# A change to a kernel

A Trainium2 kernel in raw Bass. Each change is traced through the code before it is run; then its result is given, and at the end why.

## The inputs

The reference program's inputs, by name, type and shape:

~~~text
x: float32 [64, 128, 128]
ctx_512: float32 [64, 120, 64]
L0_xattn_Wq: float32 [128, 128]
L0_xattn_Wkv: float32 [256, 64]
L0_xattn_Wo: float32 [128, 128]
L0_ffn_Wr: float32 [8, 128]
L0_ffn_br: float32 [8]
L0_ffn_W1: float32 [8, 512, 128]
L0_ffn_b1: float32 [8, 512]
L0_ffn_W2: float32 [8, 128, 512]
L0_ffn_b2: float32 [8, 128]
L1_xattn_ln1_g: float32 [128]
L1_xattn_ln1_b: float32 [128]
L1_xattn_ln2_g: float32 [128]
L1_xattn_ln2_b: float32 [128]
L1_xattn_a1_wq: float32 [16, 128, 32]
L1_xattn_a1_wk: float32 [16, 128, 32]
L1_xattn_a1_wv: float32 [16, 128, 32]
L1_xattn_a1_li1_w: float32 [512, 128]
L1_xattn_a1_li1_b: float32 [128]
L1_xattn_a1_lnx_g: float32 [128]
L1_xattn_a1_lnx_b: float32 [128]
L1_xattn_a1_lny_g: float32 [128]
L1_xattn_a1_lny_b: float32 [128]
L1_xattn_a1_ln3_g: float32 [128]
L1_xattn_a1_ln3_b: float32 [128]
L1_xattn_a1_li2_w: float32 [128, 512]
L1_xattn_a1_li2_b: float32 [512]
L1_xattn_a1_li3_w: float32 [512, 128]
L1_xattn_a1_li3_b: float32 [128]
L1_xattn_a2_wq: float32 [16, 128, 32]
L1_xattn_a2_wk: float32 [16, 64, 32]
L1_xattn_a2_wv: float32 [16, 64, 32]
L1_xattn_a2_li1_w: float32 [512, 128]
L1_xattn_a2_li1_b: float32 [128]
L1_xattn_a2_lnx_g: float32 [128]
L1_xattn_a2_lnx_b: float32 [128]
L1_xattn_a2_lny_g: float32 [64]
L1_xattn_a2_lny_b: float32 [64]
L1_xattn_a2_ln3_g: float32 [128]
L1_xattn_a2_ln3_b: float32 [128]
L1_xattn_a2_li2_w: float32 [128, 512]
L1_xattn_a2_li2_b: float32 [512]
L1_xattn_a2_li3_w: float32 [512, 128]
L1_xattn_a2_li3_b: float32 [128]
L1_ffn_router_w: float32 [128, 64]
L1_ffn_w1: float32 [64, 128, 128]
L1_ffn_w2: float32 [64, 64, 128]
~~~

## The kernel

This version passes the check below. Parts that the changes do not touch are left out, as marked.

~~~python
import concourse.bass as bass
from concourse import mybir
from contextlib import ExitStack
F32 = mybir.dt.float32
BF16 = mybir.dt.bfloat16
I32 = mybir.dt.int32
U32 = mybir.dt.uint32
ALU = mybir.AluOpType
ACT = mybir.ActivationFunctionType
AX = mybir.AxisListType
P = 128
TOK = 128
# ... lines 13 to 20 left out
E1, TOPK, CAP, I1 = 64, 4, 128, 64
# ... lines 22 to 31 left out
        return Unit(self.base, self.i, self.per, self.r + d)
def build_program(nc, t, out, NB=64):
    NTOK = NB * TOK
    TILES0 = NB + E0
    PAD0 = NTOK
    REGION0 = NTOK + P
    SLOTS0 = E0 * REGION0 + TILES0 * P
    SLOTS1 = E1 * CAP
    CROWS = TOPK * NTOK
    xs_d = nc.dram_tensor("xs_d", (SLOTS0, P), F32).ap()
    y0_d = nc.dram_tensor("y0_d", (NTOK, P), F32).ap()
    list0_d = nc.dram_tensor("list0_d", (SLOTS0, 1), I32).ap()
    xs1_d = nc.dram_tensor("xs1_d", (SLOTS1, P + 2), F32).ap()
    c_d = nc.dram_tensor("c_d", (CROWS, P), F32).ap()
    y127_d = nc.dram_tensor("y127_d", (E1, P), F32).ap()
    ctx = ExitStack()
    with ctx:
        def sb(name, shape, dt=F32):
            return ctx.enter_context(nc.sbuf_tensor(name, shape, dt))
        def sem(name):
            return ctx.enter_context(nc.semaphore(name))
        xres = sb("xres", [P, NB, P])
        ctx_all = sb("ctx_all", [CTX, NB + 1, LAT])
        ctx_sb = ctx_all[:, 1:NB + 1, :]
        pover = sb("pover", [P, NB, E1])
        big = sb("big", [P, 12288])
        W1X = 512 + 4 + P
        w1x0 = big[:, 0:E0 * W1X].rearrange("p (e f) -> p e f", e=E0)
        w2T0 = big[:, E0 * W1X:E0 * W1X + 4096].rearrange("p (e c d) -> p e c d", e=E0, c=4)
        w1S = big[:, 9248:9248 + 4 * W1X].rearrange("p (a f) -> p a f", a=4)
        w1_1 = big[:, 0:8192].rearrange("p (e f) -> p e f", e=E1)
        w2_1 = big[:, 8192:12288].rearrange("p (e h) -> p e h", e=E1 // 2)
        cst = sb("cst", [P, CST_WIDTH - 512])
        cst_i = sb("cst_i", [P, CSTI_WIDTH], I32)
        ident = cst[:, 0:128]
        ones32 = cst[:, 128:160]
        iota64 = cst[:, 160:224]
        slot0 = cst[:, 224:232]
        kmask = cst[:, 232:236]
        neghalf = cst[:, 236:237]
        tilenum = cst[0:1, 238:238 + TILES0]
        dimcol = cst[:, 318:446].rearrange("p (g m) -> p g m", g=NG)
        kone = cst[:, 446:450]
        qmask = cst[:, 450:452]
        padlist0 = cst_i[:, 0:128]
        padlist1 = cst_i[:, 128:256]
        tokid = cst_i[:, 256:264]
# ... lines 79 to 85 stand in the diff
        wkvT0 = big[0:LAT, 10496:10496 + 2 * P]
        woT0 = big[:, 10752:10752 + 2 * P]
        wrT0 = sb("wrT0", [P, E0])
        br0 = sb("br0", [P, E0])
        rw1 = sb("rw1", [P, E1])
        wq, wk, wv, li1, li2, li3 = ([sb(f"{n}{a}", [P, 512]) for a in (1, 2)]
                                     for n in ("wq", "wk", "wv", "li1", "li2", "li3"))
        b2c = [sb(f"b2c{a}", [P, 4]) for a in (1, 2)]
        li1b, li3b, g_ln, b_ln = ([sb(f"{n}{a}", [P, P]) for a in (1, 2)]
                                  for n in ("li1b", "li3b", "g_ln", "b_ln"))
        cols = sb("cols", [P, 2, 6])
        qT = sb("qT", [P, 2, 512])
        kbd = sb("kbd", [P, NG, 512])
        v_all = sb("vS", [P, VSLOT + 4 * VGROUP])
        vS = v_all[:, 0:1024].rearrange("p (a w) -> p a w", a=2)
        prob = sb("prob", [P, 2, 512])
        pT = sb("pT", [P, 2, 512])
        pTm = sb("pTm", [P, 2, 512])
        rd = sb("rd", [P, HEADS])
        rdx = sb("rdx", [P, 2 * P])
        rS = sb("rS", [P, 512])
        oT = sb("oT", [P, 2, 512])
        zS = sb("zS", [P, P])
        zT = sb("zT", [P, P])
        cstat = sb("cstat", [CTX, NB, 2])
        crs = sb("crs", [CTX, NB])
        yT = sb("yT", [P, P])
        cT = yT[0:LAT, 0:CTX]
        c2T = yT[:, 0:CTX]
        denT = sb("denT", [P, 512])
        yb = sb("yb", [P, 2, P])
        tmp = sb("tmp", [P, P])
        xx = sb("xx", [P, P])
        shared = sb("shared", [P, 1024])
        xxb = shared[:, 0:512].rearrange("p (u d) -> p u d", d=P)
        hT = shared[:, 512:1024]
        xo = sb("xo", [P, P])
        ss = sb("ss", [P, 2, P])
        ssa = sb("ssa", [P, P])
        ssb = zeros
        xp = sb("xp", [P, 2, P])
        z3 = sb("z3", [P, P])
        z3T = sb("z3T", [P, P])
        xnS = sb("xnS", [P, 2, P])
        xnT = sb("xnT", [P, P])
        st_h, st_x, st_c, st_3, st_n = (sb(n, [P, 10]) for n in
                                        ("st_h", "st_x", "st_c", "st_3", "st_n"))
# ... lines 133 to 180 left out
        xnR = big[:, 11008:11008 + 8 * P].rearrange("p (u d) -> p u d", d=P)
# ... lines 182 to 197 left out
        cb = [big[:, 512 * k:512 * k + 512] for k in range(RC)]
        csum2 = prob
        acc, acc2, outS = (big[:, 512 * RC + P * RC * k:512 * RC + P * RC * (k + 1)]
                           .rearrange("p (b d) -> p b d", d=P) for k in range(3))
        core = ctx.enter_context(nc.psum_tensor("core", [P, 4, 512], F32))
# ... lines 203 to 213 left out
        s_made = sem("s_made")
        s_init = sem("s_init")
        s_c0 = sem("s_c0")
# ... lines 217 to 264 left out
        s_wS = sem("s_wS")
# ... lines 266 to 274 left out
        s_w1 = sem("s_w1")
        s_xpay = sem("s_xpay")
        s_init1 = sem("s_init1")
# ... lines 278 to 288 left out
        class Work:
            def __init__(self, i, per, off, first, a, base):
# ... lines 291 to 293 left out
                self.batch = i * 2 + first
# ... lines 295 to 340 left out
        def _(sp):
# ... lines 342 to 353 left out
            sp.dma_start(br0[:, :], t["br0"].partition_broadcast(P)).then_inc(s_load0, 16)
            def load_rest():
                sp.dma_start(xres[:, FIRST:NB, :], x_v[:, FIRST:NB, :]).then_inc(s_x[1], 16)
                sp.dma_start(ctx_sb[:, FIRST:NB, :], c_v[:, FIRST:NB, :]).then_inc(s_x[1], 16)
            def load_matrices(a):
                for n, dst in (("wq", wq), ("wk", wk), ("wv", wv), ("li1", li1), ("li2", li2),
                               ("li3", li3), ("b2c", b2c)):
                    rows = LAT if (a == 1 and n in ("wk", "wv")) else P
                    sp.dma_start(dst[a][0:rows, :], t[f"{n}{a}"]).then_inc(s_load, 16)
                    if rows == LAT:
                        sp.dma_start(dst[a][LAT:P, :], t[f"{n}{a}"]).then_inc(s_load, 16)
            def load_vectors(a):
                for n, dst in (("li1b", li1b), ("li3b", li3b), ("g_ln", g_ln), ("b_ln", b_ln)):
                    sp.dma_start(dst[a][:, :], t[f"{n}{a}"].partition_broadcast(P)).then_inc(s_load, 16)
                for k, n in enumerate(("lnxg", "lnxb", "lnyg", "lnyb", "ln3g", "ln3b")):
                    rows = LAT if (a == 1 and n.startswith("lny")) else P
                    sp.dma_start(cols[0:rows, a, k:k + 1], t[f"{n}{a}"]).then_inc(s_load, 16)
                    if rows == LAT:
                        sp.dma_start(cols[LAT:P, a, k:k + 1], t[f"{n}{a}"]).then_inc(s_load, 16)
            def start_lists():
                sp.wait_ge(s_const, 80)
                sp.wait_ge(s_made, 5)
                rows = SLOTS0 // P
                list0_rows = list0_d.rearrange("(r q) o -> r (q o)", q=P)
                for at in range(0, rows, P):
                    n = min(P, rows - at)
                    sp.dma_start(list0_rows[at:at + n, :], padlist0[0:n, :]).then_inc(s_init, 16)
            xs1_v = xs1_d.rearrange("(p e) c -> p e c", e=E1)
            xs1_4 = xs1_d.rearrange("(p a e) c -> p a (e c)", a=E1 // 4, e=4)
            def start_rows1(k):
                sp.dma_start(xs1_4[:, 2 * k:2 * k + 2, :], rows1_4.unsqueeze(1).to_broadcast([P, 2, 4 * (P + 2)]))\
                    .then_inc(s_init1, 16)
            def load_experts0(k):
                if k < 8:
                    e = slice(k, k + 1)
                    sp.dma_start(w1x0[:, e, 0:512], t["w1T0"][:, e, :]).then_inc(s_ffnw, 16)
                    sp.dma_start(w2T0[:, e, :, :], t["w2T0"][:, e, :, :]).then_inc(s_ffnw, 16)
                else:
                    sp.dma_start(w1x0[:, :, 512:516], t["b10"]).then_inc(s_ffnw, 16)
                    sp.dma_start(w1x0[:, :, 516:W1X], t["b20"].partition_broadcast(P)).then_inc(s_ffnw, 16)
            c_rows = c_d.rearrange("(n p a) d -> n p (a d)", p=P, a=4)
            n_c = CROWS // (4 * P)
            def half_a(at):
                u = at(0)
                if u and u.batch == 0:
                    load_rest()
                    start_lists()
# ... lines 401 to 406 stand in the diff
                    load_vectors((u.batch - 12) // 4)
                if u and 18 <= u.batch < 34 and u.batch % 2 == 0:
                    start_rows1((u.batch - 18) // 2)
                if u and 36 <= u.batch <= 52 and u.batch % 2 == 0:
                    load_experts0((u.batch - 36) // 2)
            pipeline_a(sp, half_a)
            sp.wait_ge(s_filled, 1)
            for e in range(E0):
                at = sp.value_load(filled_i[0:1, e:e + 1], min_val=0, max_val=E0 * REGION0)
                n = 9 if e == E0 - 1 else 1
                sp.dma_start(xs_d[bass.ds(at, n * P), :].rearrange("(p a) d -> p a d", a=n),
                             zeros[:, :].unsqueeze(1).to_broadcast([P, n, P])).then_inc(s_pad, 16)
            for s in range(8):
                sp.wait_ge(s_sc[s], SC)
            sp.wait_ge(s_map, 1)
            sp.wait_ge(s_pad, 16 * E0)
            def tile_ids(i, k, more):
                j = i * RING + k
                at = sp.value_load(base_i[0:1, bass.ds(j, 1)], min_val=0, max_val=SLOTS0 - P)
                if positive(n := i * 32):
                    sp.wait_ge(s_ids[k], n)
                    sp.nop(nofuse=True)
                sp.dma_start(ids[:, j:j + 1], list0_d[bass.ds(at, P), :]).then_inc(s_ids[k], 16)
                if positive(n := j + 1 - RING):
                    sp.wait_ge(s_gt, n)
                    sp.nop(nofuse=True)
                sp.dma_start(xg[:, k, :], xs_d[bass.ds(at, P), :]).then_inc(s_ids[k], 16)
            ring_rounds(sp, TILES0, tile_ids, lambda last: None)
# ... lines 435 to 441 stand in the diff
                    if positive(n := y.b(1, -1)):
                        sp.wait_ge(s_x2, n)
# ... lines 444 to 461 stand in the diff
            def load_rows1(j):
                if positive(n := j // RING - 1):
                    sp.wait_ge(s_ysc[j % RING], SC + 16 * (TILES0 // RING + n))
                    sp.nop(nofuse=True)
                sp.dma_start(xg1[j % LOADS], xs1_v[:, j, :]).then_inc(s_rows[j % LOADS], 16)
            for j in range(LOADS):
                load_rows1(j)
            def store_last(i, k, more):
                sp.wait_ge(s_yl, i * RING + k + 1)
                sp.nop(nofuse=True)
                sp.dma_start(y127_d[bass.ds(i * RING + k, 1), :], ylast[127:128, k, :])\
                    .then_inc(s_yld[k], 16)
                if i * RING + k + LOADS < E1:
                    load_rows1(i * RING + k + LOADS)
            ring_rounds(sp, E1, store_last, lambda last: None)
            for k in range(RING):
                sp.wait_ge(s_yld[k], 16 * (E1 // RING))
            for q in range(2):
                sp.dma_start(y127[E1 * q:E1 * q + E1, :], y127_d).then_inc(s_y127d, 16)
            for k in range(RING):
                sp.wait_ge(s_ysc[k], SC + 16 * ((TILES0 + E1) // RING))
            c_v4 = c_d.rearrange("(t k) d -> t k d", k=TOPK)
            def load_c(i, k):
                if positive(n := (i * RC + k) - RC + 1):
                    sp.wait_ge(s_cs, n)
                    sp.nop(nofuse=True)
                sp.dma_start(cb[k].rearrange("p (k d) -> p k d", k=TOPK),
                             c_v4[bass.ds((i * RC + k) * P, P), :, :]).then_inc(s_cld[k], 16)
            def store_out(i, k):
                sp.wait_ge(s_fin, i * RC + k + 1)
                sp.nop(nofuse=True)
                sp.dma_start(out[bass.ds((i * RC + k) * P, P), :], outS[:, k, :])\
                    .then_inc(s_out[k], 16)
            for k in range(RC):
                load_c(0, k)
            for i in range(NB // RC - 1):
                for k in range(RC):
                    store_out(i, k)
                    load_c(i + 1, k)
            for k in range(RC):
                store_out(NB // RC - 1, k)
            for k in range(RC):
                sp.wait_ge(s_out[k], OUT + 16 * (NB // RC))
            sp.wait_ge(s_c0, 16 * n_c)
        @block.tensor
        def _(pe):
            mm, tr = nc.tensor.matmul, nc.tensor.transpose
# ... lines 509 to 518 left out
            pe.wait_ge(s_made, 6)
            pe.wait_ge(s_x[0], 32)
            def score_rows_a(u):
# ... lines 522 to 524 left out
                for k in range(2):
# ... lines 526 to 528 left out
                    for q in range(2):
                        for g in (2 * k, 2 * k + 1):
                            r = slice(32 * g, 32 * g + 32)
# ... lines 532 to 534 left out
            def score_columns_a(u):
                s = u.slot
                pe.wait_ge(s_anmT, u.n(1, 1))
                for j in range(4):
                    q = j // 2
                    for g in range(NG):
                        r = slice(32 * g, 32 * g + 32)
# ... lines 542 to 555 left out
            def half_a(at):
# ... lines 557 to 559 left out
                if h:
                    pe.wait_ge(s_z, h.n(1, 1))
                    tr(m0[:, 0:P], zS[:, :], ident)
                    tr(m0[0:LAT, P:P + CTX], ctx_sb[:, h.batch, :], ident[0:CTX, 0:CTX]).then_inc(s_ht, 1)
# ... lines 564 to 567 left out
                if t3:
                    pe.wait_ge(s_xn, t3.n(1, 1))
                    tr(m0[:, 256:384], xnR[:, t3.batch % 8, :], ident).then_inc(s_xnt, 1)
# ... lines 571 to 656 left out
            def score_rows(u):
# ... lines 658 to 662 left out
                for c in range(4):
                    for g in range(NG):
                        r = slice(32 * g, 32 * g + 32)
# ... lines 666 to 687 left out
            def score_columns(u):
                s, T = u.slot, u.T
                for c in range(4):
                    for g in range(NG):
                        r = slice(32 * g, 32 * g + 32)
# ... lines 693 to 696 left out
                for c in range(4):
                    for g in range(NG):
                        r = slice(32 * g, 32 * g + 32)
# ... lines 700 to 702 left out
            def context_products(h):
                for c in range(2):
                    for q, b in enumerate((obank, dbank)):
                        r = slice(LAT * q, LAT * q + LAT)
# ... lines 707 to 710 left out
                for q, b in enumerate((obank, dbank)):
                    r = slice(LAT * q, LAT * q + LAT)
# ... lines 713 to 715 left out
            def half_b(at):
# ... lines 717 to 733 left out
                if h:
# ... lines 735 to 738 left out
                    if h.a:
                        tr(m0[:, P:P + CTX], ctx_all[:, h.batch:h.batch + 2, :].rearrange("p b c -> p (b c)"),
                           ident[0:CTX, 0:CTX])
                        last = tr(m0[0:LAT, P:P + CTX], ctx_sb[:, h.batch, :], ident[0:CTX, 0:CTX])
# ... lines 743 to 750 left out
                    router_logits(t4, m1[:, 128:192], rw1, E1)
                if t6 and t6.a:
                    router_counts(t6, m1[:, 256:384], E1)
                if h:
                    pe.wait_ge(s_zT, h.n(1, 1))
                    if t:
                        pe.wait_ge(s_denT, t.l(1, 1))
                    if h.a:
                        project(h, dbank, wq[1], zT[:, :], TOK, s_qps)
                    else:
                        project(h, dbank, wk[0], yT[:, :], TOK, s_kps)
                if u:
                    pe.wait_ge(s_nm, u.l(1, 1))
                    mm(m0[:, 0:P], nm_up, identb[:, :], start=True, stop=True).then_inc(s_nmt, 1)
                if t2:
                    pe.wait_ge(s_z3, t2.l(1, 1))
                    tr(m0[:, 384:512], z3[:, :], ident).then_inc(s_z3t, 1)
                if u:
                    score_columns(u)
                if h:
                    if t:
                        pe.wait_ge(s_oTb, t.l(1, 1))
                    if h.a:
                        pe.wait_ge(s_q, h.n(1, 1))
                        context_products(h)
                    else:
                        project(h, obank, wq[0], zT[:, :], TOK, s_qps)
                if t4 and t4.a:
                    pe.wait_ge(s_lg, t4.gb(1, 1))
                if t6 and t6.a:
                    pe.wait_ge(s_cumr, t6.gb(1, 1))
                if t2:
                    if t3:
                        pe.wait_ge(s_sum, t3.l(1, 1))
                    pe.wait_ge(s_z3T, t2.l(1, 1))
                    for c in range(4):
                        last = mm(m1[:, c * P:(c + 1) * P], li2[t2.a][:, c * P:(c + 1) * P],
                                  z3T[:, :], start=True, stop=True)
                    last.then_inc(s_li2, 1)
                if t:
                    pe.wait_ge(s_oTb, t.l(1, 1))
                    if u:
                        pe.wait_ge(s_nmT, u.l(1, 1))
                    for g in range(4):
                        last = mm(m0[:, 0:P], oT[:, t.slot, g * P:(g + 1) * P],
                                  li1[t.a][:, g * P:(g + 1) * P], start=(g == 0), stop=(g == 3))
                    last.then_inc(s_li1, 1)
                if h and not h.a:
# ... lines 799 to 805 stand in the diff
                pe.nop(nofuse=True)
                tr(bank[4 + q][:, 0:P], glu[:, q, :], ident).then_inc(s_htr, 1)
            def over_t(u, j):
                pe.wait_ge(s_gT, u.count(1, -1))
                if positive(j):
                    pe.wait_ge(s_poT, j)
                tr(bank[1][:, P:2 * P], pover[:, 2 * j:2 * j + 2, :].rearrange("p b e -> p (b e)"), ident)\
                    .then_inc(s_pot, 1)
            def out1(u, q, i, k):
                pe.wait_ge(s_hT, u.count(1, 1))
                pe.wait_ge(s_y, u.count(1, -1))
                if positive(n := Unit(0, u.i, RING, u.r).count(1, -1)):
                    pe.wait_ge(s_yl, n)
                mm(bank[6 + q][:, 0:P], h0T[:, q, 0:P],
                   w2_1[:, bass.ds(i * (RING // 2) + k // 2, 1), :].rearrange("p o h -> p (o h)"),
                   start=True, stop=True).then_inc(s_yps, 1)
            def tile1(i, k, more):
                u = Unit(TILES0, i, RING, k)
                q = k % 2
                pe.wait_ge(s_gT, u.count(1, 1))
                pe.wait_ge(s_h, u.count(1, -1))
                mm(bank[2 + q][:, 0:P], xgT[:, q, :],
                   w1_1[:, bass.ds(i * RING + k, 1), :].rearrange("p o f -> p (o f)"),
                   start=True, stop=True).then_inc(s_hps, 1)
                if q == 1:
                    over_t(u.shift(2), i * (RING // 2) + k // 2)
                if i * RING + k + 2 < E1:
                    tokens_in(u.shift(2), q)
                if earlier(i, k, 1):
                    glu_t(u.shift(-1), 1 - q)
                if earlier(i, k, 2):
                    out1(u.shift(-2), q, i, k - 2)
            def end1(last):
                u = Unit(TILES0, last, RING, RING - 1)
                glu_t(u, 1)
                out1(u.shift(-1), 0, last, RING - 2)
                out1(u, 1, last, RING - 1)
            for k in range(2):
                tokens_in(Unit(TILES0, 0, RING, k), k)
            ring_rounds(pe, E1, tile1, end1)
            pe.wait_ge(s_y127d, 32)
            def step_c(i, k):
                u = Unit(0, i, RC, k)
                q, b = k % 2, i * RC + k
                if positive(n := u.count(1, -1)):
                    pe.wait_ge(s_acc, n)
                rows = slice(E1 * q, E1 * q + E1)
# ... lines 853 to 857 left out
        def _(act):
# ... lines 859 to 863 left out
                    act.wait_ge(s_ht, h.n(1, 1))
                    af(cT[:, :], m0[0:LAT, P:P + CTX], ACT.Copy)
                    af(zT[:, :], m0[:, 0:P], ACT.Copy).then_inc(s_zT, 1)
                if t3:
                    act.wait_ge(s_xnt, t3.n(1, 1))
                    af(xnT[:, :], m0[:, 256:384], ACT.Copy).then_inc(s_xnT, 1)
                if h:
                    act.wait_ge(s_qps, h.n(1, 1))
                    for q in range(2):
                        last = af(qT[:, h.slot, q * P:(q + 1) * P], m1[:, 0:P], ACT.Identity,
                                  bias=zeros[:, 0:1], scale=qmask[:, q:q + 1])
                    last.then_inc(s_q, 1)
                    for j in range(4):
                        last = af(kT2[:, h.slot, j * CTX:(j + 1) * CTX], m1[:, P:P + CTX], ACT.Identity,
                                  bias=kone[:, j:j + 1], scale=kmask[:, j:j + 1])
                    last.then_inc(s_k, 1)
                if u:
                    act.wait_ge(s_acols, u.n(1, 1))
                    for k in range(2):
                        dst = pTmb[k][0:CTX, :, :] if u.slot else pTb[0:CTX, 2 * k:2 * k + 2, :]
                        af(dst, core[0:CTX, 2 * k:2 * k + 2, :], ACT.Exp).then_inc(s_aexp, 1)
                if h:
                    if t:
                        act.wait_ge(s_aval, t.n(1, 1))
                    at_v = VSLOT * h.slot
                    af(v_all[0:CTX, at_v:at_v + 4 * VGROUP].rearrange("p (g w) -> p g w", g=NG)[:, :, 0:P]
                       .rearrange("p g (j c) -> p g j c", j=4)[:, :, :, 0:D0],
                       m1[0:CTX, 256:384].rearrange("p (g j d) -> p g j d", g=NG, j=4), ACT.Copy)\
                        .then_inc(s_v, 1)
            pipeline_a(act, half_a)
            def hidden0(u, q):
                act.wait_ge(s_hps, u.count(1, 1))
                if positive(n := u.count(1, -3)):
                    act.wait_ge(s_yps, n)
                for c in range(1, 4):
                    last = af(hidT[u.r % 4][:, c * P:(c + 1) * P], bank[2 + q][:, c * P:(c + 1) * P],
                              ACT.Relu, bias=w1S[:, u.r % 4, 512 + c:513 + c])
                last.then_inc(s_hT, 1)
            def weights0(j):
                e = act.value_load(etile_i[0:1, bass.ds(j, 1)], min_val=0, max_val=E0 - 1)
                if positive(j - 3):
                    act.wait_ge(s_y, j - 3)
                af(w1S[:, j % 4, :], w1x0[:, bass.ds(e, 1), :].rearrange("p o f -> p (o f)"), ACT.Copy)\
                    .then_inc(s_wS, 1)
            def tile0(i, k, more):
                hidden0(Unit(0, i, RING, k), k % 2)
                if i * RING + k + 2 < TILES0:
# ... lines 911 to 916 stand in the diff
            def inputs_b(h):
                act.wait_ge(s_ht, h.n(1, 1))
                if positive(n := h.l(1, 0)):
                    act.wait_ge(s_vps, n)
                if h.a:
                    af(c2T[:, :], m0[:, P:P + CTX], ACT.Identity,
                       bias=cols[:, 1, 3:4], scale=cols[:, 1, 2:3])
                else:
                    af(yT[:, :], m0[:, 0:P], ACT.Identity, bias=cols[:, 0, 3:4], scale=cols[:, 0, 2:3])
                af(zT[:, :], m0[:, 0:P], ACT.Identity, bias=cols[:, h.a, 1:2], scale=cols[:, h.a, 0:1])\
                    .then_inc(s_zT, 1)
            def half_b(at):
                u, t2, t4, t5, h = at(0), at(-2), at(-4), at(-5), at(1)
                if t4 and t4.a:
                    act.wait_ge(s_xnt, t4.gb(1, 1))
                    if h:
                        act.wait_ge(s_ht, h.n(1, 1))
                    af(xnT[:, :], m0[:, 256:384], ACT.Copy).then_inc(s_xnT, 1)
                if h:
                    inputs_b(h)
                if u:
                    af(e_warm[:, :], neghalf[:, :], ACT.Exp)
                    act.wait_ge(s_nmt, u.l(1, 1))
                    if t2:
                        act.wait_ge(s_z3t, t2.l(1, 1))
                    af(nm3T[:, :], m0[:, 0:P], ACT.Copy).then_inc(s_nmT, 1)
                if h and h.a:
                    act.wait_ge(s_qps, h.n(1, 1))
                    af(qT[:, h.slot, :], dbank[:, :], ACT.Copy).then_inc(s_q, 1)
                if h and not h.a:
                    act.wait_ge(s_kps, h.l(1, 1))
                    af(kT2[:, h.slot, :], dbank[:, :], ACT.Copy).then_inc(s_k, 1)
                if t2:
                    act.wait_ge(s_z3t, t2.l(1, 1))
                    af(z3T[:, :], m0[:, 384:512], ACT.Identity, bias=cols[:, t2.a, 5:6], scale=cols[:, t2.a, 4:5])\
                        .then_inc(s_z3T, 1)
                if u:
                    act.wait_ge(s_scoreT, u.l(1, 1))
                    if positive(n := u.l(1, 0)):
                        act.wait_ge(s_val, n)
                    for k in range(2):
                        af(pTb[0:u.T, 2 * k:2 * k + 2, :], core[0:u.T, 2 * k:2 * k + 2, :], ACT.Exp,
                           scale=SCALE).then_inc(s_pexp, 1)
                if h and h.a:
                    act.wait_ge(s_kps, h.l(1, 1))
                    act.wait_ge(s_vps, h.l(1, 1))
                    af(kT2[:, h.slot, 0:4 * CTX].rearrange("p (q w) -> p q w", q=2), pair[:, :, 0:2 * CTX],
# ... lines 964 to 1020 left out
        def _(pool):
            g_ = nc.gpsimd
            def rstd(st, added, n, rows=P, a=1.0, c=EPS):
                g_.tensor_scalar(st[0:rows, 8:9], st[0:rows, 7:8], a, c, ALU.mult, ALU.add).then_inc(added, 1)
                pool.wait_ge(added, n)
                pool.nop(nofuse=True)
                return g_.tensor_tensor(st[0:rows, 9:10], st[0:rows, 8:9], neghalf[0:rows, :], ALU.pow)
            def normalise(dst, src, st, rows=P):
                return g_.tensor_scalar(dst, src, st[0:rows, 6:7], st[0:rows, 9:10],
                                        ALU.subtract, ALU.mult)
            pool.wait_ge(s_const, 80)
            def half_a(at):
# ... lines 1033 to 1037 left out
                if t2:
                    pool.wait_ge(s_nvar, t2.n(1, 1))
                    pool.nop(nofuse=True)
                    rstd(st_n, s_nadd, t2.n(1, 1)).then_inc(s_nrstd, 1)
                    pool.wait_ge(s_nrstd, t2.n(1, 1))
                    pool.nop(nofuse=True)
                    if positive(n := t2.batch // 8 * 32):
                        pool.wait_ge(s_sc[t2.batch % 8], n)
                        pool.nop(nofuse=True)
                    if positive(n := t2.n(1, -1)):
                        pool.wait_ge(s_xnt, n)
                        pool.nop(nofuse=True)
                    normalise(xnR[:, t2.batch % 8, :], xres[:, t2.batch, :], st_n).then_inc(s_xn, 1)
                if t5:
                    if t5.off == 0 and isinstance(t5.i, int):
                        pool.wait_ge(s_init, 16 * NINIT)
                    pool.wait_ge(s_dest, t5.n(1, 1))
                    pool.nop(nofuse=True)
                    s = t5.batch % 8
                    g_.indirect_dma_start(out=list0_d, out_offset=bass.IndirectOffsetOnAxis(
                        ap=dest0[:, s:s + 1], axis=0), in_=tokid[:, s:s + 1],
                        in_offset=None).then_inc(s_sc[s], 16)
                    g_.indirect_dma_start(out=xs_d, out_offset=bass.IndirectOffsetOnAxis(
                        ap=dest0[:, s:s + 1], axis=0), in_=xnR[:, s, :],
                        in_offset=None).then_inc(s_sc[s], 16)
            pipeline_a(pool, half_a)
            def scatter(u, k, dst, at, src):
                pool.wait_ge(s_y, u.count(1, 1))
                pool.nop(nofuse=True)
                g_.indirect_dma_start(out=dst, out_offset=bass.IndirectOffsetOnAxis(
                    ap=at.bitcast(U32), axis=0), in_=src[:, k, :], in_offset=None,
                    bounds_check=dst.shape[0] - 1, oob_is_err=False)\
                    .then_inc(s_ysc[k], 16)
            def context_roots(g):
                b = slice(8 * g, 8 * g + 8)
                pool.wait_ge(s_cvar, g + 1)
                pool.nop(nofuse=True)
                g_.tensor_scalar(crs[:, b], cstat[:, b, 1], 1.0, EPS, ALU.mult, ALU.add).then_inc(s_cadd, 1)
                pool.wait_ge(s_cadd, g + 1)
                pool.nop(nofuse=True)
                g_.tensor_tensor(crs[:, b], crs[:, b], neghalf[0:CTX, :].to_broadcast([CTX, 8]), ALU.pow)\
                    .then_inc(s_crstd, 1)
            def ids_there(j):
                pool.wait_ge(s_ids[j % RING], j // RING * 32 + 32)
            tile_rows = lambda j: ids[:, j:j + 1]
            for j in range(TILES0):
                if j < NB and j % 8 == 6:
# ... lines 1085 to 1091 stand in the diff
                pool.nop(nofuse=True)
                if k == 0 and positive(n := u.l(1, 0)):
                    pool.wait_ge(s_val, n)
                    pool.nop(nofuse=True)
                g_.affine_select(out=pTmb[k][:, :, :].rearrange("p g (c s) -> p (g c) s", c=4),
                                 in_=pTb[:, 2 * k:2 * k + 2, :].rearrange("p g (c s) -> p (g c) s", c=4),
                                 compare_op=ALU.is_gt, fill=0.0, base=0, pattern=[[0, 8], [-1, P]],
                                 channel_multiplier=1).then_inc(s_pmask, 1)
            def scatter_pick(v, k):
                if v and v.a:
                    pool.wait_ge(s_xpay, v.b(1, 1))
                    pool.wait_ge(s_dest, v.gb(1, 1))
                    pool.nop(nofuse=True)
                    g_.indirect_dma_start(out=xs1_d, out_offset=bass.IndirectOffsetOnAxis(
                        ap=dest[:, v.bs, k:k + 1], axis=0), in_=xpay[:, v.bs, k, :],
                        in_offset=None, bounds_check=SLOTS1 - 1, oob_is_err=False)\
                        .then_inc(s_sc1[v.bs], 16)
            def half_b(at):
                u, t, t2, t3, t6, t7, t8, h2 = (at(0), at(-1), at(-2), at(-3), at(-6), at(-7),
                                                at(-8), at(2))
                if t2:
                    g_.tensor_tensor(ssa[:, :], xxb[:, t2.ring, :], xo[:, :], ALU.add).then_inc(s_ssa, 1)
                    pool.wait_ge(s_ssa, t2.l(1, 1))
                    pool.nop(nofuse=True)
                    if t2.a:
                        g_.tensor_tensor(ssb[:, :], ssa[:, :], xres[:, t2.batch, :], ALU.add).then_inc(s_ssb, 1)
                        pool.wait_ge(s_ssb, t2.b(1, 1))
                        pool.nop(nofuse=True)
                    if positive(n := t2.l(1, -1)):
                        pool.wait_ge(s_sum, n)
                        pool.nop(nofuse=True)
                    g_.tensor_tensor(ss[:, t2.slot, :], (ssb if t2.a else ssa)[:, :], li3b[t2.a][:, :], ALU.add)\
                        .then_inc(s_ss, 1)
                scatter_pick(t7, 1)
                scatter_pick(t8, 3)
                if h2:
                    pool.wait_ge(s_hvar, h2.n(1, 1))
                    pool.nop(nofuse=True)
                    if h2.a:
                        rstd(st_h, s_hadd, h2.n(1, 1)).then_inc(s_hrstd, 1)
                    else:
                        rstd(st_h, s_hadd, h2.n(1, 1), a=1.0 + EPS, c=EPS * EPS).then_inc(s_hrstd, 1)
                if t3 and t3.a:
                    pool.wait_ge(s_nvar, t3.gb(1, 1))
                    pool.nop(nofuse=True)
                    rstd(st_n, s_nadd, t3.gb(1, 1)).then_inc(s_nrstd, 1)
                scatter_pick(t8, 2)
                if u and u.a == 0:
                    mask_pair(u, 0)
                    mask_pair(u, 1)
                if h2:
                    pool.wait_ge(s_xvar, h2.l(1, 1))
                    pool.nop(nofuse=True)
                    rstd(st_x, s_xadd, h2.l(1, 1)).then_inc(s_xrstd, 1)
                    pool.wait_ge(s_xrstd, h2.l(1, 1))
                    if positive(n := h2.n(1, 0)):
                        pool.wait_ge(s_ht, n)
                        pool.nop(nofuse=True)
                    normalise(zS[:, :], xx[:, :], st_x).then_inc(s_z, 1)
                    if positive(n := h2.l(1, -3)):
                        pool.wait_ge(s_xo, n)
                        pool.nop(nofuse=True)
                    g_.tensor_tensor(xxb[:, h2.ring, :], xx[:, :], li1b[h2.a][:, :], ALU.add)\
                        .then_inc(s_xxb, 1)
                scatter_pick(t6, 0)
                if t:
                    pool.wait_ge(s_3var, t.l(1, 1))
# ... lines 1159 to 1165 stand in the diff
                u = Unit(0, i, RC, k)
                pool.wait_ge(s_cld[k], CLD + u.i * 16 + 16)
                pool.nop(nofuse=True)
                if positive(n := u.count(1, -1)):
                    pool.wait_ge(s_fin, n)
                    pool.nop(nofuse=True)
                g_.tensor_tensor(csum2[:, k % 2, 0:256], cb[k][:, 0:256], cb[k][:, 256:512],
                                 ALU.add).then_inc(s_cs, 1)
            for j in range(NB):
                step_c(j // RC, j % RC)
        @block.vector
        def _(dve):
            v_ = nc.vector
            def after():
                dve.drain()
            def copy(o, i):
                return v_.tensor_copy(o, i)
            def norm_stats(st, src, done, rows=P):
                v_.bn_stats(st[0:rows, 0:6], src)
                after()
                v_.bn_aggr(st[0:rows, 6:8], st[0:rows, 0:6]).then_inc(done, 1)
            def normalise(dst, src, st, rows=P):
                return v_.tensor_scalar(dst, src, st[0:rows, 6:7], st[0:rows, 9:10],
                                        ALU.subtract, ALU.mult)
            v_.memset(zeros[:, :], 0.0).then_inc(s_made, 1)
            v_.memset(onesb[:, :], 1.0)
            v_.memset(count1[:, :], 0.0)
            v_.memset(nma, 0.0)
            v_.memset(ctx_all[:, 0, :], 0.0)
            v_.memset(v_all[:, :], 0.0).then_inc(s_made, 1)
            dve.wait_ge(s_made, 2)
            for s in range(2):
                v_.memset(v_all[:, VSLOT * s:VSLOT * s + 4 * VGROUP].rearrange("p (g w) -> p g w", g=NG)[:, :, 0:P]
                          .rearrange("p g (j c) -> p g j c", j=4)[:, :, :, D0:D0 + 1], 1.0)
            dve.wait_ge(s_const, 80)
            copy(count0[:, :], slot0)
# ... lines 1202 to 1207 stand in the diff
            for s in range(2):
                copy(pay_i[:, s, :, 0], cst_i[:, 264 + 4 * s:268 + 4 * s])
            dve.wait_ge(s_load0, 16 * 6)
            v_.tensor_scalar(wqT0[:, :], wqT0[:, :], float(D0) ** -0.5, None, ALU.mult)\
                .then_inc(s_made, 1)
            dve.wait_ge(s_x[0], 32)
            def top_a(v):
                dve.wait_ge(s_lg, v.n(1, 1))
                dve.nop(nofuse=True)
                v_.max(out=v8[:, :], in_=lg[:, 0:E0]).then_inc(s_apick, 1)
            def index_a(v):
                dve.wait_ge(s_apick, v.n(2, 1))
                dve.nop(nofuse=True)
                v_.max_index(i8[:, :], v8[:, :], lg[:, 0:E0]).then_inc(s_apick, 1)
            def mask_a(v):
                dve.wait_ge(s_apick, v.n(2, 2))
                v_.tensor_tensor(mask_b[:, 0:E0], iota64[:, 0:E0], i8[:, 0:1].to_broadcast([P, E0]),
                                 ALU.is_equal).then_inc(s_mask, 1)
            def positions_a(v):
                v_.tensor_tensor(pos[:, 0:E0], dbank[:, P:P + E0], count0[:, :], ALU.add).then_inc(s_apos, 1)
            def counts_a(v):
                dve.wait_ge(s_apos, v.n(2, 1))
                v_.tensor_tensor(count0[:, :], dbank[:, P + E0:P + 2 * E0], count0[:, :], ALU.add)\
                    .then_inc(s_cumr, 1)
            def weighted_a(v):
                v_.tensor_tensor(posw[:, 0:E0], pos[:, 0:E0], mask_b[:, 0:E0], ALU.mult).then_inc(s_apos, 1)
            def tokens_a(v):
                s = v.batch % 8
                if positive(n := v.batch // 8 * 32):
                    dve.wait_ge(s_sc[s], n)
                v_.tensor_scalar(tokid[:, s:s + 1], tokid[:, s:s + 1], 8.0 * P, None, ALU.add)
            def dest_a(v):
                dve.wait_ge(s_apos, v.n(2, 2))
                v_.tensor_reduce(dest0[:, v.batch % 8:v.batch % 8 + 1], posw[:, 0:E0], AX.X, ALU.max).then_inc(s_dest, 1)
            def maxima_a(u):
                for k in range(2):
                    dve.wait_ge(s_ascore, u.n(2, k + 1))
                    dve.nop(nofuse=True)
                    last = v_.tensor_reduce(nma[:, 16:P + 16].rearrange("p (g k) -> p g k", g=NG)[:, 2 * k:2 * k + 2, 0:4],
                                            core[:, 2 * k:2 * k + 2, 0:4 * CTX]
                                            .rearrange("p g (j t) -> p g j t", j=4),
                                            AX.X, ALU.max, negate=True)
                last.then_inc(s_anm, 1)
            def add_maxima_a(u):
                dve.wait_ge(s_anmt, u.n(1, 1))
                dve.wait_ge(s_q, u.n(1, 1))
                v_.tensor_tensor(qT[:, u.slot, 0:2 * P], qT[:, u.slot, 0:2 * P], obank[:, 0:2 * P], ALU.add)\
# ... lines 1255 to 1270 left out
            def half_a(at):
# ... lines 1272 to 1274 left out
                if h2:
                    v_.bn_stats(st_h[:, 0:6], xres[:, h2.batch, :]).then_inc(s_hst, 1)
# ... lines 1277 to 1281 left out
                if t2:
                    dve.wait_ge(s_li1, t2.n(1, 1))
                    v_.tensor_tensor(xres[:, t2.batch, :], xres[:, t2.batch, :], m0[:, 0:P], ALU.add)\
# ... lines 1285 to 1292 left out
                if t2:
# ... lines 1294 to 1296 left out
                    v_.bn_stats(st_n[:, 0:6], xres[:, t2.batch, :]).then_inc(s_nst, 1)
# ... lines 1298 to 1308 left out
                if h2:
# ... lines 1310 to 1312 left out
                    normalise(zS[:, :], xres[:, h2.batch, :], st_h).then_inc(s_z, 1)
# ... lines 1314 to 1412 left out
            def first_rows(h):
                s, b = h.bs, h.batch
                dve.wait_ge(s_y0[s], h.pair(16) + 16)
                v_.tensor_tensor(xres[:, b, :], xres[:, b, :], yb[:, s, :], ALU.add).then_inc(s_x2, 1)
            def first_stats(h):
                if h.a == 0:
                    dve.wait_ge(s_x2, h.b(1, 1))
                    v_.bn_stats(st_h[:, 0:6], xres[:, h.batch, :]).then_inc(s_ln, 1)
# ... lines 1421 to 1425 left out
            def centre(h):
                src = xp[:, h.bs, :] if h.a else xres[:, h.batch, :]
# ... lines 1428 to 1503 left out
            def overflow_weights(v):
                v_.scalar_tensor_tensor(pover[:, v.batch, :], expl[:, :], rsum[:, :], over[:, :],
# ... lines 1506 to 1517 left out
            def half_b(at):
# ... lines 1519 to 1542 left out
                if t3:
                    dve.wait_ge(s_ss, t3.l(1, 1))
                    dve.wait_ge(s_li3, t3.l(1, 1))
                    dst = xres[:, t3.batch, :] if t3.a else xp[:, t3.bs, :]
# ... lines 1547 to 1557 left out
                if t3 and t3.a:
                    dve.wait_ge(s_sum, t3.l(1, 1))
                    v_.bn_stats(st_n[:, 0:6], xres[:, t3.batch, :]).then_inc(s_n6, 1)
# ... lines 1561 to 1591 left out
                if t3 and t3.a:
# ... lines 1593 to 1595 left out
                    v_.scalar_tensor_tensor(xnS[:, t3.bs, :], xres[:, t3.batch, :], st_n[:, 6:7],
# ... lines 1597 to 1690 left out
def layouts(np, a):
# ... lines 1692 to 1725 left out
    o["w2_1"] = c(a["L1_ffn_w2"].reshape(E1 // 2, 2 * I1, P).transpose(1, 0, 2))
# ... lines 1727 to 1741 left out
~~~

## The check

Each version is built for the chip and then run in the instruction-level simulator with its race detector on. The run must end, and the outputs must be finite and agree with the reference within bounds. A version can fail by a data race, a semaphore race, a deadlock, NaN or inf, wrong values, a read of memory that it has not written, or a refusal by the build. The simulator fills memory that was never written with NaN and refuses most reads of bytes that still belong to an earlier tile.

## Change 1, to the kernel above

~~~diff
--- before.py
+++ after.py
@@ -79,7 +79,7 @@
         ltri = sb("ltri", [P, P], BF16)
         onesb = sb("onesb", [P, P], BF16)
         zeros = sb("zeros", [P, P])
-        zeros4 = big[:, 0:512]
+        zeros4 = big[:, 9248:9248 + 512]
         rows1_4 = big[:, 9760:9760 + 4 * (P + 2)]
         rows1_i = rows1_4.bitcast(I32).rearrange("p (e c) -> p e c", c=P + 2)
         wqT0 = big[:, 10368:10368 + P]
@@ -401,6 +401,8 @@
                 if u and u.batch >= 2:
                     sp.wait_ge(s_zT, u.n(1, 0))
                     sp.nop(nofuse=True)
+                if u:
+                    sp.dma_start(c_rows[u.batch], zeros4).then_inc(s_c0, 16)
                 if u and u.batch in (10, 14):
                     load_matrices((u.batch - 10) // 4)
                 if u and u.batch in (12, 16):
@@ -435,7 +437,6 @@
             for k in range(RING):
                 sp.wait_ge(s_ysc[k], SC + 16 * (TILES0 // RING))
             sp.wait_ge(s_y, TILES0)
-            sp.wait_ge(s_made, 7)
             def half_b(at):
                 y, t3 = at(4), at(-3)
                 if y and y.a == 0:
@@ -444,18 +445,11 @@
                         sp.nop(nofuse=True)
                     sp.dma_start(yb[:, y.bs, :], y0_d[bass.ds(y.batch * P, P), :])\
                         .then_inc(s_y0[y.bs], 16)
-                if t3 and t3.a and t3.batch < n_c // 2:
-                    for k in range(2):
-                        sp.dma_start(c_rows[2 * t3.batch + k], zeros4).then_inc(s_c0, 16)
-                if t3 and t3.a and t3.batch == n_c // 2 + 2:
-                    sp.wait_ge(s_c0, 16 * n_c)
-                    sp.nop(nofuse=True)
-                if t3 and t3.a and n_c // 2 + 2 <= t3.batch < n_c // 2 + 10:
-                    k = t3.batch - n_c // 2 - 2
-                    e = slice(8 * k, 8 * k + 8)
+                if t3 and t3.a and t3.batch in (4, 6):
+                    e = slice(0, E1 // 2) if t3.batch == 4 else slice(E1 // 2, E1)
                     sp.dma_start(w1_1[:, e, :], t["w1_1"][:, e, :]).then_inc(s_w1, 16)
-                    e = slice(4 * k, 4 * k + 4)
-                    sp.dma_start(w2_1[:, e, :], t["w2_1"][:, e, :]).then_inc(s_w1, 16)
+                if t3 and t3.a and t3.batch == 8:
+                    sp.dma_start(w2_1, t["w2_1"]).then_inc(s_w1, 16)
             pipeline_b(sp, half_b)
             for s in range(2):
                 sp.wait_ge(s_sc1[s], 64 * (NB // 2))
@@ -799,7 +793,7 @@
                     pe.wait_ge(s_k, h.n(1, 1))
                     mm(dbank[:, :], yT[:, :], wv[0][:, :], start=True, stop=True).then_inc(s_vps, 1)
             pipeline_b(pe, half_b)
-            pe.wait_ge(s_w1, 16 * 16)
+            pe.wait_ge(s_w1, 48)
             def glu_t(u, q):
                 pe.wait_ge(s_h, u.count(1, 1))
                 pe.wait_ge(s_hT, u.count(1, -1))
@@ -911,6 +905,8 @@
                     weights0(i * RING + k + 2)
             act.wait_ge(s_map, 1)
             act.wait_ge(s_ffnw, 288)
+            act.wait_ge(s_c0, 16 * (CROWS // (4 * P)))
+            act.wait_ge(s_init1, 16 * 8)
             weights0(0)
             weights0(1)
             ring_rounds(act, TILES0, tile0, lambda last: None)
@@ -1085,7 +1081,7 @@
                     context_roots(j // 8)
                 ids_there(j)
                 scatter(Unit(0, 0, RING, j), j % RING, y0_d, tile_rows(j), yS)
-            g_.memset(zeros4, 0.0).then_inc(s_made, 1)
+            pool.wait_ge(s_c0, 16 * (CROWS // (4 * P)))
             pool.wait_ge(s_init1, 16 * 8)
             def mask_pair(u, k):
                 pool.wait_ge(s_pexp, u.l(2, k + 1))
@@ -1159,7 +1155,6 @@
                     pool.nop(nofuse=True)
                     rstd(st_3, s_3add, t.l(1, 1)).then_inc(s_3rstd, 1)
             pipeline_b(pool, half_b)
-            pool.wait_ge(s_c0, 16 * (CROWS // (4 * P)))
             for j in range(E1):
                 scatter(Unit(TILES0, 0, RING, j), j % RING, c_d, xg1_i[j % LOADS][:, P:P + 1], yS1)
             def step_c(i, k):
@@ -1202,6 +1197,7 @@
             copy(pickb[:, :, :], rS[:, :].rearrange("p (c t) -> p c t", c=4))
             copy(identb[:, :], ident)
             copy(ltri[:, :], xx[:, :]).then_inc(s_made, 1)
+            v_.memset(zeros4, 0.0)
             v_.memset(rows1_4, 0.0).then_inc(s_made, 1)
             dve.wait_ge(s_made, 4)
             copy(rows1_i[:, :, P:P + 2], padlist1.rearrange("p (e c) -> p e c", c=2)[:, 0:4, :]).then_inc(s_made, 1)
~~~

### Trace

**Step 1. The hunks.**
- Views: `zeros4` moves from `big[:, 0:512]` to `big[:, 9248:9760]`.
- SP `half_a`: one `c_rows[u.batch]` zero store per batch on `s_c0`.
- SP before `half_b`: `wait_ge(s_made, 7)` goes.
- SP `half_b`: zero stores and the `s_c0` wait go; sixteen weight loads become three, at `t3.batch` 4, 6, 8.
- PE: the `s_w1` threshold goes from 256 to 48.
- ACT: waits on `s_c0` and `s_init1` before `weights0(0)`.
- Pool: `memset(zeros4)` goes, `s_c0` wait in its place; the later `s_c0` wait goes.
- DVE: `memset(zeros4, 0.0)` before the `rows1_4` memset.

**Step 2. What lies over 9248:9760?** `slot0` has 8 columns and is copied to `count0`; with E0 = 8, `W1X` = 512+4+128 = 644 and `w1x0` is 0:5152. `w2T0` is 5152:9248. `w1S` is 9248:11824. `rows1_4` is 9760:10280, `wqT0` 10368:10496, `wkvT0` 10496:10752, `woT0` 10752:11008, `xnR` 11008:12032. So `zeros4` ends exactly where `rows1_4` starts, and `load_experts0` for k = 7 ends exactly at 9248. In the pass over phase A only `w1S` shares the bytes among the printed views. Lines 182 to 197 may name further views; they are left out.

**Step 3. Is `zeros4` written before the first store reads it?** `s_made` counts: `zeros` 1, `v_all` 2, `ltri` 3, `rows1_4` 4, `rows1_i` 5, `wqT0` 6. The new memset carries no increment, but it stands before the `rows1_4` memset on DVE's strict FIFO, and two more increments follow. At batch 0 SP runs `start_lists()`, which has `sp.wait_ge(s_made, 5)`, and only after it comes `sp.dma_start(c_rows[u.batch], zeros4)`. Could the uncounted memset still be in flight at 5? The Trainium skill's VectorE page says that after every DVE op the next op does not start until the pipe empties unless it is not held, and that one intervening op removes the stale read. Here the `rows1_4` memset follows, then `dve.wait_ge(s_made, 4)`, then the copy with increment 5. The memset is complete well before 5.

**Step 4. The count of `s_made`.** The seventh increment is gone with the Pool memset. Its one printed waiter, `sp.wait_ge(s_made, 7)`, is gone too. PE waits for 6, still reached by the `wqT0` scaling. The new memset does not move any threshold.

**Step 5. Shapes and trip counts of the zero stores.** NTOK = 8192, CROWS = 32768, `n_c` = 32768/512 = 64. `c_rows[b]` is [128, 512], `zeros4` is [128, 512]. Batches 0, 1, ..., 63 each give one store, so all 64 row blocks are covered once and `s_c0` ends at 1024. ACT and Pool wait for 16*(32768/512) = 1024; SP's last wait is 16*64 = 1024. Several DMAs share the semaphore, yet only the full total is waited for, so partial completions cannot satisfy it. The batch is already used as an integer in `u.batch in (10, 14)`.

**Step 6. Does ACT overwrite `zeros4` under a store?** `weights0(0)` writes 9248:9892, all of `zeros4` and a part of `rows1_4`; `weights0(1)` writes 9892:10536. Before either stand `act.wait_ge(s_c0, 1024)` and `act.wait_ge(s_init1, 128)`. `start_rows1` runs at batches 18, 20, ..., 32, eight calls, 128. Both sources have been read in full.

**Step 7. Can those ACT waits hang?** SP issues all of them inside its `half_a`, where its printed wait `s_zT` at `u.n(1, 0)` is met by ACT's own `half_a`, which precedes `weights0`. Nothing SP needs there comes from after ACT's new waits. No cycle.

**Step 8. Are `c_d` writes ordered?** Pool's scatters into `c_d` come after `pipeline_b`, and Pool now waits for `s_c0` before `pipeline_b`; the removed later wait is covered by program order. Pool's `s_init1` wait before `scatter_pick` remains. SP's `load_c` reads `c_d` only after `s_ysc` from those scatters, which were issued past Pool's wait. The zero stores are thus ordered before the reads too.

**Step 9. The early weight loads.** `w1_1` covers 0:8192, `w2_1` 8192:12288. The former start was batch 34; it is now batch 4. Which old users could still be busy? Expert weights and `w1S` are consumed by the tile phase, and SP waits for `s_ysc` on all rings and `sp.wait_ge(s_y, TILES0)` before `half_b`. `xnR` as a DMA source is closed by `sp.wait_ge(s_sc[s], SC)`. `zeros4` and `rows1_4`: SP does not itself wait for `s_c0` before the loads any more. ACT waited for both, then `weights0` raised `s_wS`, tiles ran on those weights, and `s_y` reached TILES0. The PE line that waits for `s_wS` is left out, but `s_hT` from ACT's `hidden0`, issued after ACT's waits, feeds the output products as well; so SP's `s_y` wait follows them. The former zero memset at 0:512, which the `s_made` 7 wait guarded, no longer exists, so removing that guard uncovers nothing.

**Step 10. Load shapes and `s_w1`.** Batch 4 takes experts 0:32, batch 6 takes 32:64, each [128, 32, 128] on both sides. `w2_1` is [128, 32, 128], and `layouts` gives reshape (32, 128, 128) transposed to (128, 32, 128). Each batch meets `t3.a` once, so three increments give 48, equal to PE's threshold. Rows are contiguous, 16 KiB per partition, far below the descriptor limit. Each load is plain fp32 on SP, legal there.

**Step 11. Neighbours.** On Pool the memset's removal leaves two successive waits, then `half_b`, whose first instruction works on `xxb`, not on `big`. On SP the new store sits after a wait and nop. No SBUF space changes, since `zeros4` is a view.

**Step 12. Weighing.** No fault follows from the printed lines. The riskiest new access is `weights0(0)` overwriting `zeros4`, closed by `act.wait_ge(s_c0, 16 * (CROWS // (4 * P)))`; next is the load of `w2_1` at batch 8, closed by `sp.wait_ge(s_y, TILES0)`. The remaining doubt is an unseen view of `big` used early in phase B or at 9248:9760 in phase A. The forecast is that the version passes.

Verdict before the run: it passes the check (chance of passing: 83 in 100).

### Result

The version passed the check. It also gave the right result on a Trainium2 chip.

## Why change 1 passed

A near version failed with a data race:

~~~text
RaceCondition: Single-core race (core 0)
WRITE(big) without proper synchronization with prior op READ(big) that updates s_c0 to 1024, but this WRITE only waited on s_c0 >= 848. The prior op is SDMA packets on HWDGE queue of SP (qSPDynamicHW) engines 0,1,2,3,4,5,6,7,8,9,10,11,12,13,14,15 (#146 on engine 0).
Prior Instruction I-325 :  SP DMACopy out=[dt.float32@c_d_set+4128768:[[512, 128], [1, 512]]] in=[dt.float32@big_set+9248:[[12288, 128], [1, 512]]] queue=qSPDynamicHW mode=Copy oob_is_err=True cce_op=AluOpType.bypass single_packet=False ant_dge_precooked=True  update:S[s_c0]+=16
[cut]
~~~

From that version to this one:

~~~diff
--- before.py
+++ after.py
@@ -906,4 +906,6 @@
             act.wait_ge(s_map, 1)
             act.wait_ge(s_ffnw, 288)
+            act.wait_ge(s_c0, 16 * (CROWS // (4 * P)))
+            act.wait_ge(s_init1, 16 * 8)
             weights0(0)
             weights0(1)
~~~

The easiest place to break is the reuse of `big`. `zeros4` is now `big[:, 9248:9248 + 512]`, and `w1S` starts at the same column, so `weights0(0)` overwrites the source of the 64 zero stores. The line that keeps it right is `act.wait_ge(s_c0, 16 * (CROWS // (4 * P)))`: 16 × 64 = 1024.

The near version lacks that line. Its message names the read of `big_set+9248` by the store to `c_d_set+4128768`, which is block 63, the last (4128768 / 65536). The write is likely an ACT `weights0` copy; the message does not name it.

The 848 fits `act.wait_ge(s_ffnw, 288)`. The last of those 18 loads is issued at batch 52, behind stores 0 to 52, and 53 × 16 = 848. This link is inferred. The checker seems to credit stores queued ahead of an awaited DMA. Within one ring that holds for their reads, since a later packet's write comes after an earlier packet's read. Across engines nothing is ordered: completion is not FIFO per issuing engine, and a later DMA that runs on fewer engines proves nothing about the others. Either way stores 53 to 63, issued after that load, are not covered.

The deciding rule is from the message: the overwrite must be ordered after the last read, here by waiting for the count that this read brings. The DMA page adds that only the full count proves completion. The `rows1_4` reads are closed in the same way by `act.wait_ge(s_init1, 16 * 8)`. Whether that wait is needed is not shown: those reads are issued by batch 32, before the last load that `s_ffnw` counts, and a version with the first wait and without this one was not run.

The trace in hindsight. The forecast was right. Step 6 decided it: it names the overlap of 9248:9892 with `zeros4` and the two ACT waits, 1024 and 128, that close it. The near version's message confirms the first of these.

The remark in step 11 that the new store sits after a wait and nop holds only from batch 2 on. Step 2 left unseen views of `big` open, and step 9 left the PE wait on `s_wS` open, bridging it with `s_hT`. The pass settles both for the checker, and the right result on the chip supports them there without proving every ordering.

To carry over. When a DMA source is moved onto a buffer that another engine later overwrites, check that the overwriting engine waits for the full semaphore count of every DMA that reads it, or is otherwise ordered after those reads. A wait on a load issued before such a DMA does not stand in for it; a wait on a load issued later from the same queue does so if that load writes on every ring that the read uses.
